# A change to a kernel

A Trainium2 kernel in raw Bass. Each change is traced through the code before it is run; then its result is given, and at the end why.

## The inputs

From the reference program:

~~~python
kernel_name = 'mk_vit_tower_postln_d1_tok_img512_r4_aa7d07'
~~~

The reference program's inputs, by name, type and shape:

~~~text
x: float32 [8, 32, 32, 29]
L0_tok_W: float32 [29, 128]
L0_attn_Wl: float32 [16, 128, 128]
L0_attn_bl: float32 [16, 128]
L0_attn_Wq: float32 [16, 128, 32]
L0_attn_Wk: float32 [16, 128, 32]
L0_attn_Wv: float32 [16, 128, 32]
L0_attn_Wo: float32 [128, 512]
L0_attn_bo: float32 [128]
L0_ffn_Wq: float32 [128, 1024]
L0_ffn_bq: float32 [1024]
L0_ffn_keys: float32 [8, 2, 64, 64]
L0_ffn_w_down: float32 [4096, 128]
L0_ffn_w_up: float32 [4096, 128]
~~~

## The kernel

This version passes the check below. Parts that the changes do not touch are left out, as marked.

~~~python
from contextlib import ExitStack
import concourse.bass as bass
import numpy as np
from concourse import mybir
from concourse.alu_op_type import AluOpType as ALU
F32 = mybir.dt.float32
BF16 = mybir.dt.bfloat16
F16 = mybir.dt.float16
I32 = mybir.dt.int32
U32 = mybir.dt.uint32
ACT = mybir.ActivationFunctionType
AX_X = mybir.AxisListType.X
P = 128
B, SEQ, FEAT, D = 8, 1024, 29, 128
HEADS, HD = 16, 32
HG = 4
GROUPS = HEADS // HG
QT = SEQ // P
POOL_HEADS = (3, 3)
CHUNK = 512
EPS = 1e-5
PARTS = 2
EXACT = 3 * HD
MAX_UNIT = 64.0
Q_STACK = (0, 1, 0)
K_STACK = (0, 0, 1)
RING = 4
UNITS = [(c, kt) for c in range(SEQ // CHUNK) for kt in range((c + 1) * CHUNK // P)]
PIECES = [(qt, tuple(range(h, h + n))) for qt in range(QT)
          for n in ((4, 4, 2, 2, 1, 1, 1, 1)[qt],) for h in range(0, HG, n)]
PIECE_SLOTS = {4: 3, 5: 4, 6: 4, 7: 4, 8: 3, 9: 2, 10: 2}
TOTAL1_AT = 0
VALUES_AT = 1
PROJECT_AT = 11
ROWS_AT = 10
TOTAL0_AT = 10
OUT_AT = 1
DEVIATE_AT = OUT_AT + 1
SCALE_AT = OUT_AT + 2
def pieces_at(u):
    first = sum(n for v, n in PIECE_SLOTS.items() if v < u)
    return PIECES[first:first + PIECE_SLOTS.get(u, 0)]
def unit_span(c, kt):
    q0 = max(CHUNK * c, P * kt)
    return q0, CHUNK * (c + 1) - q0
PROLOGUE_USES = (["fold0", "fold1", "bias", "outbias", "embed", "q", "k", "v"] + [("max",) + p for p in PIECES]
# ... lines 47 to 66 left out
def attention(nc, ins, h1, outer):
    ctx = outer.enter_context(ExitStack())
    def sb(name, shape, dt):
        return ctx.enter_context(nc.sbuf_tensor(name, shape, dt))
    def sem(name):
        return ctx.enter_context(nc.semaphore(name))
    wide = [ctx.enter_context(nc.psum_tensor(f"wide{i}", [P, SEQ], F32)) for i in range(2)]
    score = [ctx.enter_context(nc.psum_tensor(f"score{i}", [P, CHUNK], F32)) for i in range(2)]
    mixed = [ctx.enter_context(nc.psum_tensor(f"mixed{c}", [P, CHUNK], F32)) for c in range(2)]
# ... lines 76 to 82 left out
    ident = cst[:, 0, :]
# ... lines 84 to 105 left out
    stats = sb("stats", [P, QT, 6], F32)
    moments = sb("moments", [P, QT, 2], F32)
    rstd = sb("rstd", [P, QT], F32)
    eps = sb("eps", [P, 1], F32)
    passed = sem("passed")
# ... lines 111 to 134 left out
    LOADS_W, LOADS_C = 8, 3
    SETUP_OPS = 7
    STACK_INC = 16 * HG * 2 * len(Q_STACK)
    ROWS_INC = 16 * PARTS
# ... lines 139 to 141 left out
    def prologue_use(name):
        n = PROLOGUE_USES.index(name)
        return n % 2, n // 2
    def is_first(b):
        return isinstance(b, int) and b == 0
    def loop_use(b, g, name, last):
        n = len(PROLOGUE_USES) + uses[is_first(b), last].index((g, name))
        if is_first(b):
            return n % 2, n // 2
        return n % 2, b * (per_iter // 2) + (n + in_first - per_iter) // 2
    def image_of(b, g):
        return b if g == GROUPS - 1 else b - 1
    def using(b, g, name, last):
        return prologue_use(name) if b is None else loop_use(b, g, name, last)
    def wait_empty(eng, buf, k):
        eng.wait_ge(wide_free[buf], k)
    def wait_read(eng, buf, k):
        eng.wait_ge(wide_free[buf], k + 1)
    def operand(b, g, i):
        return "qk"[i] + ("1" if b is None and g == 1 else "")
    def ahead_of(b, g, step):
        if b is None:
            return g, g, g
        return GROUPS * b + g + step, (g + step) % GROUPS, (g + step) % 2
    def same_parity_before(b, g, step):
        return 0 if b is None else 2 * b + (g + step) // 2
    def add_up(eng, unit_engine, sem_done, b, g, u, h0, h1_):
# ... lines 169 to 187 left out
        else:
            eng.wait_ge(sem_done, RING + 12 * n + u)
            unit_engine.tensor_tensor(dst, dst, src, ALU.add).then_inc(sem_done, 1)
    def looped(eng, body):
        body(0, False)
        with eng.Fori(1, B - 1) as b:
            body(b, False)
        body(B - 1, True)
    block = ctx.enter_context(nc.Block())
    @block.sync
    def _(sp):
        sp.dma_start(wl, ins["Wl"].rearrange("h o i -> o h i")).then_inc(weights_loaded, 16)
        for j, name in enumerate(("Wq", "Wk", "Wv")):
            sp.dma_start(w3[:, j], ins[name].rearrange("h o d -> o h d")).then_inc(weights_loaded, 16)
        sp.dma_start(blT[:], ins["blT"]).then_inc(weights_loaded, 16)
        sp.dma_start(woT[:], ins["WoT"].rearrange("(g p) d -> p g d", p=P)).then_inc(weights_loaded, 16)
        sp.dma_start(bo[:], ins["bo"].rearrange("(a d) -> a d", a=1).broadcast_to([P, D])).then_inc(weights_loaded, 16)
        sp.dma_start(wtok[:], ins["Wtok"]).then_inc(weights_loaded, 16)
        sp.dma_start(cst[:], ins["cst"]).then_inc(consts_loaded, 16)
        sp.dma_start(peT[:], ins["peT"]).then_inc(consts_loaded, 16)
        sp.dma_start(peb[:], ins["pe"].rearrange("(t p) d -> p t d", p=P)).then_inc(consts_loaded, 16)
        sp.dma_start(x_next[:], ins["xT"][0]).then_inc(x_next_loaded, 16)
        def stack_parts(b, g, last):
            n, _gm, par = ahead_of(b, g, 2)
            if b is not None:
                sp.wait_ge(score_full, 48 * (GROUPS * b + g + 1))
            for part in range(PARTS):
                for i, plan in enumerate((Q_STACK, K_STACK)):
                    if part == 0:
                        sp.wait_ge(rounded, 2 * n + i + 1)
                    else:
                        wait_read(sp, *using(b, g, operand(b, g, i), last))
                    for row in [r for r in range(len(plan)) if plan[r] == part]:
                        for h in range(HG):
                            sp.dma_start(stack[par][i][HD * row:HD * row + HD, h, :],
                                         parts[i][HD * h:HD * h + HD, part, :]).then_inc(stacked[par], 16)
        def stack_rows(b, g, last):
            n, _gm, par = ahead_of(b, g, 1)
            for part in range(PARTS):
                if part == 0:
                    sp.wait_ge(rows_split, n + 1)
                else:
                    wait_read(sp, *using(b, g, "rows", last))
                dst = stack[par][0][EXACT + part:EXACT + part + 1, :, :].rearrange("o h (t q) -> o (h t) q", q=P)
                sp.dma_start(dst, neg_parts[:, part, :]).then_inc(rows_stacked, 16)
        def x_of(b):
            return ins["xT"][bass.ds(b, 1)].rearrange("o f s -> (o f) s") if not isinstance(b, int) else ins["xT"][b]
        stack_parts(None, 0, False)
        stack_rows(None, 0, False)
        stack_parts(None, 1, False)
        def body(b, last):
            for g in range(GROUPS):
                if not (last and g == GROUPS - 1):
                    stack_rows(b, g, last)
                if not (last and g >= GROUPS - 2):
                    stack_parts(b, g, last)
                if g == 0 and not last:
                    sp.dma_start(x_next[:], x_of(b + 1)).then_inc(x_next_loaded, 16)
                if g == 1:
                    sp.dma_start(x_here[:], x_of(b)).then_inc(x_here_loaded, 16)
        looped(sp, body)
    @block.tensor
    def _(pe):
# ... lines 251 to 277 left out
        def embed(b, g, last):
            buf, k = using(b, g, "embed", last)
            wait_empty(pe, buf, k)
            pe.wait_ge(x_next_loaded, 16 if b is None else 16 * (b + 2))
            for c in range(2):
                mm = nc.tensor.matmul(wide[buf][:, CHUNK * c:CHUNK * (c + 1)], wtok[:],
                                      x_next[:, CHUNK * c:CHUNK * (c + 1)], start=True, stop=True)
            mm.then_inc(wide_full[buf], 1)
# ... lines 286 to 322 left out
        def turn_maxima(b, g, last):
            buf, k = using(b, g, "rows", last)
            wait_empty(pe, buf, k)
            wait_read(pe, *using(b, g, ("max",) + PIECES[-2], last))
            wait_read(pe, *using(b, g, ("max",) + PIECES[-1], last))
            nc.tensor.transpose(wide[buf][0:HG * QT, 0:P], maxima[:].rearrange("p h t -> p (h t)"), ident)\
              .then_inc(wide_full[buf], 1)
# ... lines 330 to 358 left out
        def total(b, g, c, last):
            n = GROUPS * b + g
            buf, k = loop_use(b, g, f"total{c}", last)
            wait_empty(pe, buf, k)
            pe.wait_ge(pool_sums, RING + 12 * n + (4, 12)[c])
            pe.wait_ge(dve_sums, RING + 12 * n + (4, 12)[c])
            for h in range(HG):
                mm = nc.tensor.matmul(wide[buf][HD * h:HD * h + HD, 0:CHUNK], ones[:], sums[c][:, h, :],
                                      start=True, stop=True)
            mm.then_inc(wide_full[buf], 1)
# ... lines 369 to 389 left out
        def body(b, last):
            for g in range(GROUPS):
                one, two = not (last and g >= GROUPS - 1), not (last and g >= GROUPS - 2)
                for u in range(len(UNITS)):
                    todo = list(pieces_at(u)) if one else []
                    for h in range(HG):
                        key_scores(b, g, u, h)
                        if todo:
                            max_scores(b, g, todo.pop(0), last)
                    if u >= 1:
                        mix(b, g, u - 1)
                    if u == VALUES_AT and one:
                        project(b, g, 2, last)
                    if u == TOTAL1_AT and not (is_first(b) and g == 0):
                        total(b, g - 1, 1, last)
                    if u == OUT_AT and g == 0 and not is_first(b):
                        out_map(b, -1, last)
                    if u == PROJECT_AT and two:
                        if g == GROUPS - 2:
                            embed(b, g, last)
                        project(b, g, 0, last)
                        project(b, g, 1, last)
                    if u == ROWS_AT and one:
                        turn_maxima(b, g, last)
                    if u == TOTAL0_AT:
                        total(b, g, 0, last)
                mix(b, g, len(UNITS) - 1)
            if last:
                total(b, GROUPS - 1, 1, last)
                out_map(b, GROUPS - 1, last)
        looped(pe, body)
    @block.scalar
    def _(act):
        for half in range(2):
            buf, k = prologue_use(f"fold{half}")
            act.wait_ge(wide_full[buf], k + 1)
            src = wide[buf][:].rearrange("p (a r) -> p a r", a=2)[:, :, 0:384]\
                .rearrange("p a (h j d) -> p a h j d", h=4, j=3)
            for j in range(3):
                for a in range(2):
                    dst = wqkv[:, j, 256 * half + 128 * a:256 * half + 128 * (a + 1)]
                    final = j == 2 and a == 1
                    nc.scalar.copy(dst.rearrange("p (h d) -> p h d", h=4), src[:, a, :, j, :])\
                      .then_inc(wide_free[buf] if final else copied, 1)
        def round_operand(b, g, i, last):
            buf, k = using(b, g, operand(b, g, i), last)
            n, gm, _par = ahead_of(b, g, 2)
            if b is not None or g == 1:
                before = (g + 1) % 2
                act.wait_ge(stacked[before], STACK_INC * (1 + (0 if b is None else same_parity_before(b, g, 1))))
            act.wait_ge(wide_full[buf], k + 1)
            bcol = bias[:, i * GROUPS + gm:i * GROUPS + gm + 1]
            nc.scalar.activation(parts[i][:, 0, :], wide[buf][:], ACT.Identity, bias=bcol).then_inc(rounded, 1)
        def copy_values(b, g, last):
            buf, k = using(b, g, "v", last)
            _n, _gm, par = ahead_of(b, g, 1)
            act.wait_ge(wide_full[buf], k + 1)
            nc.scalar.copy(values[par][:].rearrange("p t c -> p (t c)"), wide[buf][:]).then_inc(wide_free[buf], 1)
        def deviate(b, g):
            act.wait_ge(moments_ready, 2 * QT * (image_of(b, g) + 1))
            nc.scalar.activation(rstd[:], moments[:, :, 1], ACT.Sqrt, bias=eps[:, 0:1]).then_inc(deviation, 1)
        wait_read(act, *prologue_use("bias"))
        for i in range(2):
            round_operand(None, 0, i, False)
        copy_values(None, 0, False)
        for i in range(2):
            round_operand(None, 1, i, False)
        def body(b, last):
            for g in range(GROUPS):
                n = GROUPS * b + g
                one, two = not (last and g >= GROUPS - 1), not (last and g >= GROUPS - 2)
                for u in range(len(UNITS)):
                    _q0, w = unit_span(*UNITS[u])
                    act.wait_ge(mixes, 12 * n + u + 1)
                    act.wait_ge(pool_sums, 12 * n + u + 1)
                    act.wait_ge(dve_sums, 12 * n + u + 1)
                    for h in range(HG):
                        act.wait_ge(score_full, 48 * n + HG * u + h + 1)
                        nc.scalar.activation(probs[u % RING][:, h, 0:w], score[h % 2][:, 0:w], ACT.Exp)\
                          .then_inc(exponentials, 1)
                    if u == VALUES_AT and one:
                        copy_values(b, g, last)
                    if u == DEVIATE_AT and g == 0 and not is_first(b):
                        deviate(b, -1)
                    if u == PROJECT_AT and two:
                        round_operand(b, g, 0, last)
                        round_operand(b, g, 1, last)
            if last:
                deviate(b, GROUPS - 1)
        looped(act, body)
    @block.gpsimd
    def _(pool):
        def body(b, last):
            for g in range(GROUPS):
                for u in range(len(UNITS)):
                    add_up(pool, nc.gpsimd, pool_sums, b, g, u, 0, POOL_HEADS[UNITS[u][0]])
        looped(pool, body)
    @block.vector
    def _(dve):
# ... lines 489 to 496 left out
        for par in range(2):
# ... lines 498 to 505 left out
        for g in range(GROUPS):
            nc.vector.tensor_scalar(bv_wide[:, g, :], bv_wide[:, g, :], bias[:, 2 * GROUPS + g:2 * GROUPS + g + 1],
                                    None, ALU.add).then_inc(bias_spread, 1)
        buf, k = prologue_use("outbias")
        dve.wait_ge(wide_full[buf], k + 1)
        dve.wait_ge(weights_loaded, 16 * LOADS_W)
        nc.vector.tensor_tensor(bo[:], bo[:], wide[buf][:, 0:D], ALU.add).then_inc(wide_free[buf], 1)
        wait_read(dve, buf, k)
        nc.vector.tensor_tensor(peb[:], peb[:], bo[:, None, :].broadcast_to([P, QT, D]), ALU.add)\
          .then_inc(setup_done, 1)
        dve.wait_ge(setup_done, SETUP_OPS)
        def add_positions(b, g, last):
            buf, k = using(b, g, "embed", last)
            dve.wait_ge(wide_full[buf], k + 1)
            nc.vector.tensor_tensor(h0T[:], wide[buf][:], peT[:], ALU.add).then_inc(wide_free[buf], 1)
        def low_part(b, g, i, last):
            buf, k = using(b, g, operand(b, g, i), last)
            n, gm, _par = ahead_of(b, g, 2)
            dve.wait_ge(rounded, 2 * n + i + 1)
            bcol = bias[:, i * GROUPS + gm:i * GROUPS + gm + 1]
            nc.vector.scalar_tensor_tensor(parts[i][:, 1, :], wide[buf][:], bcol, parts[i][:, 0, :], ALU.add,
                                           ALU.subtract).then_inc(wide_free[buf], 1)
        def piece_max(b, g, piece, last):
            qt, heads = piece
# ... lines 530 to 542 left out
        def split_maxima(b, g, last):
            buf, k = using(b, g, "rows", last)
            n = ahead_of(b, g, 1)[0]
            src = wide[buf][0:HG * QT, 0:P]
            dve.wait_ge(wide_full[buf], k + 1)
            if b is not None:
                dve.wait_ge(rows_stacked, ROWS_INC * n)
            nc.vector.tensor_scalar(neg_parts[:, 0, :], src, -1.0 / MAX_UNIT, None, ALU.mult).then_inc(rows_split, 1)
            dve.wait_ge(rows_split, n + 1)
            nc.vector.scalar_tensor_tensor(neg_parts[:, 1, :], src, -1.0 / MAX_UNIT, neg_parts[:, 0, :],
                                           ALU.mult, ALU.subtract).then_inc(wide_free[buf], 1)
        def normalise(b, g, c, last):
            n = GROUPS * b + g
            buf, k = loop_use(b, g, f"total{c}", last)
            dve.wait_ge(wide_full[buf], k + 1)
            nc.vector.reciprocal(recip[:], wide[buf][:, 0:CHUNK]).then_inc(wide_free[buf], 1)
            wait_read(dve, buf, k)
            nc.vector.tensor_tensor(catT[:, g % GROUPS, CHUNK * c:CHUNK * (c + 1)], mixed[c][:], recip[:], ALU.mult)\
              .then_inc(mixed_free[c], 1)
        def centre(b, g, last):
# ... lines 563 to 565 left out
            nc.vector.tensor_tensor(y[:].rearrange("p t d -> p (t d)"), wide[buf][:],
                                    peb[:].rearrange("p t d -> p (t d)"), ALU.add).then_inc(wide_free[buf], 1)
            wait_read(dve, buf, k)
            for t in range(QT):
                nc.vector.bn_stats(stats[:, t, :], y[:, t, :]).then_inc(moments_ready, 1)
            dve.wait_ge(moments_ready, 2 * QT * image + QT)
            dve.sem_inc(passed, 1)
            for t in range(QT):
                nc.vector.bn_aggr(moments[:, t, :], stats[:, t, :]).then_inc(moments_ready, 1)
            dve.wait_ge(moments_ready, 2 * QT * (image + 1))
            nc.vector.tensor_tensor(y[:], y[:], moments[:, :, 0:1].broadcast_to([P, QT, D]), ALU.subtract)\
              .then_inc(centred, 1)
        def scale(b, g):
            image = image_of(b, g)
            dve.wait_ge(deviation, image + 1)
            nc.vector.reciprocal(rstd[:], rstd[:]).then_inc(rstd_ready, 1)
            dve.wait_ge(centred, image + 1)
            dve.wait_ge(rstd_ready, image + 1)
            dst = h1[:, QT * image:QT * (image + 1), :] if isinstance(image, int) else h1[:, bass.ds(image * QT, QT), :]
            nc.vector.tensor_tensor(dst, y[:], rstd[:, :, None].broadcast_to([P, QT, D]), ALU.mult).then_inc(normed, 1)
            dve.wait_ge(normed, image + 1)
        add_positions(None, 0, False)
# ... lines 588 to 594 left out
        def body(b, last):
            for g in range(GROUPS):
                one, two = not (last and g >= GROUPS - 1), not (last and g >= GROUPS - 2)
                for u in range(len(UNITS)):
                    for piece in (pieces_at(u) if one else ()):
                        piece_max(b, g, piece, last)
                    if u >= 1:
                        add_up(dve, nc.vector, dve_sums, b, g, u - 1, POOL_HEADS[UNITS[u - 1][0]], HG)
                    if u == TOTAL1_AT and not (is_first(b) and g == 0):
                        normalise(b, g - 1, 1, last)
                    if u == OUT_AT and g == 0 and not is_first(b):
                        centre(b, -1, last)
                    if u == SCALE_AT and g == 0 and not is_first(b):
                        scale(b, -1)
                    if u == PROJECT_AT and two:
                        if g == GROUPS - 2:
                            add_positions(b, g, last)
                        low_part(b, g, 0, last)
                        low_part(b, g, 1, last)
                    if u == ROWS_AT and one:
                        split_maxima(b, g, last)
                    if u == TOTAL0_AT:
                        normalise(b, g, 0, last)
                add_up(dve, nc.vector, dve_sums, b, g, len(UNITS) - 1, POOL_HEADS[-1], HG)
            if last:
                normalise(b, GROUPS - 1, 1, last)
                centre(b, GROUPS - 1, last)
                scale(b, GROUPS - 1)
        looped(dve, body)
    return ctx
def piece_column(qt, x):
    return (P, 2 * P, CHUNK, CHUNK, 0, 0, 0, 0)[qt] * x
TILES = B * SEQ // P
KEYS, TOPK, FH = 64, 8, 8
EXPERTS = KEYS * KEYS
BLOCKS = EXPERTS // P
SLOTS = 2 * FH
CHOSEN = FH * TOPK
CANDS = 20
HALF = P // 2
BANK_PAIRS = CHUNK // (2 * BLOCKS)
BANKS = HALF // BANK_PAIRS
BIAS_PARTS = 3
SCALE = float(2 ** 14)
FLOOR = 12582912.0
def candidates(a, b, out):
    rows = lambda lo, hi, n: a[:, :, lo:hi, None].broadcast_to([P, FH, hi - lo, n])
    cols = lambda n, m: b[:, :, None, 0:n].broadcast_to([P, FH, m, n])
    at = lambda lo, m, n: out[:, :, lo:lo + m * n].rearrange("p h (m n) -> p h m n", m=m)
    return [(rows(0, 1, 8), cols(8, 1), at(0, 1, 8)), (rows(1, 2, 4), cols(4, 1), at(8, 1, 4)),
            (rows(2, 4, 2), cols(2, 2), at(12, 2, 2)), (rows(4, 8, 1), cols(1, 4), at(16, 4, 1))]
def feed_forward(nc, ins, h1, out, outer):
    ctx = outer.enter_context(ExitStack())
    def sb(name, shape, dt):
        return ctx.enter_context(nc.sbuf_tensor(name, shape, dt))
    def sem(name):
        return ctx.enter_context(nc.semaphore(name))
    def psum(name, shape):
        return ctx.enter_context(nc.psum_tensor(name, shape, F32))
# ... lines 654 to 657 left out
    up_ps = psum("up_ps", [P, CHUNK])
# ... lines 659 to 670 left out
    ident, iota = cst[:, 0, :], cst[:, 1, :]
# ... lines 672 to 680 left out
    codes = sb("codes", [P, FH, CANDS], F32)
    best = sb("best", [P, FH, TOPK], F32)
    place = sb("place", [P, FH, TOPK], U32)
    placef = sb("placef", [P, FH, TOPK], F32)
    below_max = sb("below_max", [P, FH, TOPK], F32)
    expo = sb("expo", [P, FH, TOPK], F32)
    denom = sb("denom", [P, FH], F32)
    match = sb("match", [P, CANDS, CHOSEN], F32)
    expert = sb("expert", [P, CHOSEN], F32)
    choice = sb("choice", [P, 3, CHOSEN], F32)
    turned16 = sb("turned16", [P, 2, HALF], F16)
    weight16 = sb("weight16", [P, 2, HALF], F16)
    row_hot = sb("row_hot", [P, P, HALF], F16)
    block_hot = sb("block_hot", [P, BLOCKS, HALF], F16)
    sided = sb("sided", [P, 2, 2, BLOCKS, HALF], F16)
    vals = sb("vals", [P, BLOCKS, P], F32)
    y = sb("y_ffn", [P, D], F32)
    stats = sb("stats_ffn", [P, 6], F32)
    moments = sb("moments_ffn", [P, 2], F32)
    rstd = sb("rstd_ffn", [P, 1], F32)
    result = [sb(f"result{i}", [P, D], F32) for i in range(2)]
    passed = sem("passed_ffn")
    small_loaded = sem("small_loaded")
# ... lines 704 to 718 left out
    coding = sem("coding")
    lowered = sem("lowered")
    matching = sem("matching")
    exponed = sem("exponed")
    deciding = sem("deciding")
# ... lines 724 to 726 left out
    built = sem("built")
    inner_full = sem("inner_full")
    rectified = sem("rectified")
    weight_full = sem("weight_full")
    weighted = sem("weighted")
    up_full = sem("up_full")
    added = sem("added")
    moments_done = sem("moments_done")
    deviated = sem("deviated")
    inverted = sem("inverted")
    finished = sem("finished")
    stored = [sem(f"stored{i}") for i in range(2)]
    DECIDE = 7
    def looped(eng, body):
        with eng.Fori(0, TILES // 2 - 2) as pair:
            for par in range(2):
                body(2 * pair + par, pair, par, 3)
        for i in range(TILES - 4, TILES):
            body(i, i // 2, i % 2, min(3, TILES - 1 - i))
    block = ctx.enter_context(nc.Block())
    @block.sync
    def _(sp):
        sp.dma_start(wqT, ins["WqT_ffn"]).then_inc(small_loaded, 16)
        sp.dma_start(keysT, ins["keysT"]).then_inc(small_loaded, 16)
        sp.dma_start(bqT, ins["bqT"]).then_inc(small_loaded, 16)
        sp.dma_start(cst[:], ins["cst_ffn"]).then_inc(small_loaded, 16)
        sp.dma_start(down[:], ins["downT"].rearrange("d (n e) -> d n e", e=P)).then_inc(down_loaded, 16)
        sp.wait_ge(bias_parts, 4)
        for part in range(BIAS_PARTS):
            sp.dma_start(bkey[part:part + 1, :], bkey_row[:, part, :]).then_inc(bias_loaded, 16)
        sp.wait_ge(key_folded, 2)
        sp.dma_start(up[:], ins["up"].rearrange("(n e) d -> e n d", e=P)).then_inc(up_loaded, 16)
        def body(i, pair, par, ahead):
            sp.wait_ge(finished, i + 1)
            dst = out[bass.ds(i, 1)] if not isinstance(i, int) else out[i:i + 1]
            sp.dma_start(dst.rearrange("o p d -> (o p) d"), result[par][:]).then_inc(stored[par], 16)
        looped(sp, body)
        for par in range(2):
            sp.wait_ge(stored[par], 16 * (TILES // 2 + 1))
    @block.tensor
    def _(pe):
# ... lines 768 to 772 left out
        flat = weight_ps[:].rearrange("p a b -> p (a b)")
# ... lines 774 to 780 left out
        def turn_tokens(j, par):
            pe.wait_ge(x_copied, j + 1)
            pe.wait_ge(keys_ready, j)
            nc.tensor.transpose(key_ps[:, 0:P], xs[par][:], ident).then_inc(x_turned, 1)
        def score_keys(j, par):
            pe.wait_ge(xT_ready, j + 1)
            for c in range(2):
                cols = slice(CHUNK * c, CHUNK * (c + 1))
                nc.tensor.matmul(key_ps[:, cols], xT[par][:], wkey[:, cols], start=True, stop=False)
                mm = nc.tensor.matmul(key_ps[:, cols], ones16[:], bkey[:, cols], start=False, stop=True)
            mm.then_inc(keys_scored, 1)
        def turn_choices(j):
            pe.wait_ge(deciding, DECIDE * (j + 1))
            pe.wait_ge(low_ready, j)
            for k in range(3):
                for side in range(2):
                    mm = nc.tensor.matmul(turn_ps[CHOSEN * side:CHOSEN * (side + 1), HALF * k:HALF * (k + 1)],
                                          choice[:, k, :], ident[:, HALF * side:HALF * (side + 1)],
                                          start=True, stop=True)
            mm.then_inc(choices_turned, 1)
        def inner(i, par):
            for k in range(BANKS):
                pe.wait_ge(rectified, BANKS * i + k + 1)
                for n in range(4 * k, 4 * k + 4):
                    mm = nc.tensor.matmul(inner_ps[:, k % 2, P * (n % 4):P * (n % 4 + 1)], down[:, n, :], xT[par][:],
                                          start=True, stop=True)
                mm.then_inc(inner_full, 1)
        def expert_weights(i):
            for k in range(BANKS):
                if k % (BANKS // 2) == 0:
                    pe.wait_ge(built, 5 * i + 4 + k // (BANKS // 2))
                pe.wait_ge(weighted, BANKS * i + k + 1)
                for s in range(BANK_PAIRS):
                    t = BANK_PAIRS * k + s
                    for part in range(2):
                        mm = nc.tensor.matmul(weight_ps[:, k % 2, 2 * BLOCKS * s:2 * BLOCKS * (s + 1)],
                                              row_hot[:, :, t], sided[:, part, :, :, t],
                                              start=(part == 0), stop=(part == 1))
                mm.then_inc(weight_full, 1)
        def up_product(i):
            pe.wait_ge(weighted, 2 + BANKS * (i + 1))
            pe.wait_ge(added, i + 1)
            for n in range(BLOCKS):
                mm = nc.tensor.matmul(up_ps[:, 0:D], vals[:, n, :], up[:, n, :],
                                      start=(n == 0), stop=(n == BLOCKS - 1))
            mm.then_inc(up_full, 1)
        for j in range(2):
            turn_tokens(j, j)
            score_keys(j, j)
        pe.wait_ge(down_loaded, 16)
        inner(0, 0)
        turn_choices(0)
        turn_tokens(2, 0)
        score_keys(2, 0)
        pe.wait_ge(up_loaded, 16)
        def body(i, pair, par, ahead):
            expert_weights(i)
            if ahead:
                turn_choices(i + 1)
            up_product(i)
            if ahead:
                inner(i + 1, 1 - par)
            if ahead == 3:
                turn_tokens(i + 3, 1 - par)
                score_keys(i + 3, 1 - par)
        looped(pe, body)
    @block.scalar
    def _(act):
        act.wait_ge(key_folded, 1)
        nc.scalar.copy(wkey[:], key_ps[:]).then_inc(key_copied, 1)
        def copy_tokens(j, par):
            act.wait_ge(x_turned, j + 1)
            nc.scalar.copy(xT[par][:], key_ps[:, 0:P]).then_inc(xT_ready, 1)
        def copy_keys(j):
            act.wait_ge(topped, 2 * j)
            act.wait_ge(keys_scored, j + 1)
            nc.scalar.copy(keyscore[:].rearrange("p s n -> p (s n)"), key_ps[:]).then_inc(keys_ready, 1)
        def exponentiate(j):
            act.wait_ge(lowered, j + 1)
            act.wait_ge(deciding, DECIDE * j)
            nc.scalar.activation(expo[:], below_max[:], ACT.Exp).then_inc(exponed, 1)
        def copy_choices(j):
            act.wait_ge(built, 5 * j)
            act.wait_ge(choices_turned, j + 1)
            nc.scalar.copy(turned16[:].rearrange("p a t -> p (a t)"), turn_ps[:, 0:2 * HALF]).then_inc(turned_ready, 1)
            nc.scalar.copy(weight16[:, 0, :], turn_ps[:, 2 * HALF:3 * HALF]).then_inc(turned_ready, 1)
        def rectify(i):
            for k in range(BANKS):
                act.wait_ge(inner_full, BANKS * i + k + 1)
                nc.scalar.activation(vals[:, 4 * k:4 * k + 4, :].rearrange("p n t -> p (n t)"), inner_ps[:, k % 2, :],
                                     ACT.Relu, scale=1.0 / SCALE).then_inc(rectified, 1)
        def deviate(i):
            act.wait_ge(moments_done, 2 * (i + 1))
            nc.scalar.activation(rstd[:], moments[:, 1:2], ACT.Sqrt, bias=eps[:, 0:1]).then_inc(deviated, 1)
        for j in range(2):
            copy_tokens(j, j)
            copy_keys(j)
        rectify(0)
        exponentiate(0)
        copy_choices(0)
        copy_tokens(2, 0)
        copy_keys(2)
        exponentiate(1)
        def body(i, pair, par, ahead):
            if ahead:
                copy_choices(i + 1)
                rectify(i + 1)
            if ahead >= 2:
                exponentiate(i + 2)
            if ahead == 3:
                copy_tokens(i + 3, 1 - par)
                copy_keys(i + 3)
            deviate(i)
        looped(act, body)
    @block.gpsimd
    def _(pool):
        def copy_x(j, par, late):
            if late:
                pool.wait_ge(x_turned, j - 1)
                pool.sem_inc(passed, 1)
            src = h1[:, bass.ds(j, 1), :] if not isinstance(j, int) else h1[:, j:j + 1, :]
            nc.gpsimd.tensor_copy(xs[par][:, None, :], src).then_inc(x_copied, 1)
        def decode(j):
            pool.wait_ge(topped, 2 * (j + 1))
            pool.sem_inc(passed, 1)
            nc.gpsimd.tensor_copy(ranksf[:], ranks[:]).then_inc(coding, 1)
            pool.wait_ge(coding, 3 * j + 1)
            pool.sem_inc(passed, 1)
            nc.gpsimd.tensor_scalar(ranksf[:, :, 0, :], ranksf[:, :, 0, :], float(KEYS), None, ALU.mult)\
              .then_inc(coding, 1)
            pool.wait_ge(coding, 3 * j + 2)
            ops = candidates(ranksf[:, :, 0, :], ranksf[:, :, 1, :], codes)
            for a, b, o in ops:
                last = nc.gpsimd.tensor_tensor(o, a, b, ALU.add)
            last.then_inc(coding, 1)
            pool.wait_ge(picked, 2 * (j + 1))
            pool.wait_ge(exponed, j)
            nc.gpsimd.tensor_tensor(below_max[:], best[:], best[:, :, 0:1].broadcast_to([P, FH, TOPK]),
                                    ALU.subtract).then_inc(lowered, 1)
            nc.gpsimd.tensor_copy(placef[:], place[:]).then_inc(matching, 1)
            pool.wait_ge(matching, 3 * j + 1)
            pool.wait_ge(deciding, DECIDE * j)
            pool.sem_inc(passed, 1)
            flat = placef[:].rearrange("p h k -> p (h k)")
            for c in range(CANDS):
                last = nc.gpsimd.tensor_scalar(match[:, c, :], flat, float(c), None, ALU.is_equal)
            last.then_inc(matching, 1)
            pool.wait_ge(matching, 3 * j + 2)
            pool.wait_ge(coding, 3 * j + 3)
            view = match[:].rearrange("p c (h k) -> p c h k", h=FH)
            per_cand = codes[:].rearrange("p h c -> p c h")[:, :, :, None].broadcast_to([P, CANDS, FH, TOPK])
            nc.gpsimd.tensor_tensor(view, view, per_cand, ALU.mult).then_inc(matching, 1)
        copy_x(0, 0, False)
        copy_x(1, 1, False)
        pool.wait_ge(ffn_setup, 5)
        decode(0)
        copy_x(2, 0, True)
        decode(1)
        def body(i, pair, par, ahead):
            if ahead == 3:
                copy_x(i + 3, 1 - par, True)
            if ahead >= 2:
                decode(i + 2)
        looped(pool, body)
    @block.vector
    def _(dve):
        dve.sem_inc(rectified, 2)
        dve.sem_inc(weighted, 2)
        dve.sem_inc(added, 1)
        for par in range(2):
            dve.sem_inc(stored[par], 16)
        nc.vector.memset(ones16[:], 1.0).then_inc(ffn_setup, 1)
        nc.vector.memset(eps[:], EPS).then_inc(ffn_setup, 1)
        nc.vector.memset(bkey[:], 0.0).then_inc(ffn_setup, 1)
        dve.wait_ge(ffn_setup, 3)
        dve.wait_ge(small_loaded, 16 * 4)
        nc.vector.tensor_copy(numbers[:], iota[:, :, None].broadcast_to([P, P, HALF])).then_inc(ffn_setup, 1)
        dve.wait_ge(key_folded, 2)
        src = weight_ps[0:1, :, :].rearrange("p a b -> p (a b)")
        nc.vector.tensor_copy(bkey_row[:, 0, :], src).then_inc(bias_parts, 1)
        dve.wait_ge(bias_parts, 1)
        nc.vector.tensor_tensor(bkey_rest[:], src, bkey_row[:, 0, :], ALU.subtract).then_inc(bias_parts, 1)
        dve.wait_ge(bias_parts, 2)
        nc.vector.tensor_copy(bkey_row[:, 1, :], bkey_rest[:]).then_inc(bias_parts, 1)
        dve.wait_ge(bias_parts, 3)
        nc.vector.tensor_tensor(bkey_row[:, 2, :], bkey_rest[:], bkey_row[:, 1, :], ALU.subtract)\
          .then_inc(bias_parts, 1)
        dve.wait_ge(bias_parts, 4)
        nc.vector.memset(sided[:], 0.0).then_inc(ffn_setup, 1)
        dve.wait_ge(ffn_setup, 5)
        def search(j):
            dve.wait_ge(keys_ready, j + 1)
            dve.wait_ge(matching, 3 * j)
            dve.sem_inc(passed, 1)
            for s in range(SLOTS):
                last = nc.vector.max(tops[:, s // 2, s % 2, :], keyscore[:, s, :])
            last.then_inc(topped, 1)
            dve.wait_ge(topped, 2 * j + 1)
            dve.sem_inc(passed, 1)
            for s in range(SLOTS):
                last = nc.vector.max_index(ranks[:, s // 2, s % 2, :], tops[:, s // 2, s % 2, :], keyscore[:, s, :])
            last.then_inc(topped, 1)
            for a, b, o in candidates(tops[:, :, 0, :], tops[:, :, 1, :], cand):
                last = nc.vector.tensor_tensor(o, a, b, ALU.add)
            last.then_inc(summed, 1)
            dve.wait_ge(summed, j + 1)
            dve.sem_inc(passed, 1)
            for h in range(FH):
                last = nc.vector.max(best[:, h, :], cand[:, h, :])
            last.then_inc(picked, 1)
            dve.wait_ge(picked, 2 * j + 1)
            dve.sem_inc(passed, 1)
            for h in range(FH):
                last = nc.vector.max_index(place[:, h, :], best[:, h, :], cand[:, h, :])
            last.then_inc(picked, 1)
        def decide(j, step):
            n = DECIDE * j
            if step == 0:
                dve.wait_ge(matching, 3 * (j + 1))
                nc.vector.tensor_reduce(expert[:], match[:].rearrange("p c x -> p x c"), AX_X, ALU.add)\
                  .then_inc(deciding, 1)
            if step == 1:
                dve.wait_ge(exponed, j + 1)
                nc.vector.tensor_reduce(denom[:], expo[:], AX_X, ALU.add).then_inc(deciding, 1)
            if step == 2:
                dve.wait_ge(deciding, n + 1)
                dve.wait_ge(choices_turned, j)
                nc.vector.tensor_scalar(choice[:, 1, :], expert[:], 1.0 / P, 0.5 - 0.5 / P, ALU.mult, ALU.subtract)\
                  .then_inc(deciding, 1)
            if step == 3:
                dve.wait_ge(deciding, n + 2)
                nc.vector.reciprocal(denom[:], denom[:]).then_inc(deciding, 1)
            if step == 4:
                dve.wait_ge(deciding, n + 3)
                nc.vector.tensor_scalar(choice[:, 1, :], choice[:, 1, :], FLOOR, FLOOR, ALU.add, ALU.subtract)\
                  .then_inc(deciding, 1)
            if step == 5:
                dve.wait_ge(deciding, n + 4)
                nc.vector.scalar_tensor_tensor(choice[:, 2, :].rearrange("p (h k) -> p h k", h=FH), expo[:], SCALE,
                                               denom[:, :, None].broadcast_to([P, FH, TOPK]), ALU.mult, ALU.mult)\
                  .then_inc(deciding, 1)
            if step == 6:
                dve.wait_ge(deciding, n + 5)
                nc.vector.scalar_tensor_tensor(choice[:, 0, :], choice[:, 1, :], -float(P), expert[:],
                                               ALU.mult, ALU.add).then_inc(deciding, 1)
        def low_parts(j):
            dve.wait_ge(turned_ready, 2 * (j + 1))
            nc.vector.tensor_tensor(weight16[:, 1, :], turn_ps[:, 2 * HALF:3 * HALF], weight16[:, 0, :],
                                    ALU.subtract).then_inc(low_ready, 1)
        def build_blocks(j):
            nc.vector.tensor_tensor(block_hot[:], numbers[:, 0:BLOCKS, :],
                                    turned16[:, 1, None, :].broadcast_to([P, BLOCKS, HALF]), ALU.is_equal)\
              .then_inc(built, 1)
            dve.wait_ge(low_ready, j + 1)
            dve.wait_ge(built, 5 * j + 1)
            for side in range(2):
                rows = slice(CHOSEN * side, CHOSEN * (side + 1))
                shape = [CHOSEN, 2, BLOCKS, HALF]
                nc.vector.tensor_tensor(sided[rows, :, side, :, :], block_hot[rows, None, :, :].broadcast_to(shape),
                                        weight16[rows, :, None, :].broadcast_to(shape), ALU.mult).then_inc(built, 1)
        def build_rows(half):
            cols = slice(HALF // 2 * half, HALF // 2 * (half + 1))
            nc.vector.tensor_tensor(row_hot[:, :, cols], numbers[:, :, cols],
                                    turned16[:, 0, None, cols].broadcast_to([P, P, HALF // 2]), ALU.is_equal)\
              .then_inc(built, 1)
        def weigh(i, k):
            dve.wait_ge(rectified, 2 + BANKS * i + BANKS)
            dve.wait_ge(weight_full, BANKS * i + k + 1)
            v = vals[:].rearrange("p n (s t) -> p s n t", s=2)[:, :, :, BANK_PAIRS * k:BANK_PAIRS * (k + 1)]
            nc.vector.tensor_tensor(v, weight_ps[:, k % 2, :].rearrange("p (t s n) -> p s n t", s=2, n=BLOCKS), v,
                                    ALU.mult).then_inc(weighted, 1)
        def moments_of(i):
            dve.wait_ge(up_full, i + 1)
            here = h1[:, bass.ds(i, 1), :] if not isinstance(i, int) else h1[:, i:i + 1, :]
            nc.vector.tensor_tensor(y[:, None, :], up_ps[:, None, 0:D], here, ALU.add).then_inc(added, 1)
            dve.wait_ge(added, i + 2)
            nc.vector.bn_stats(stats[:], y[:]).then_inc(moments_done, 1)
            dve.wait_ge(moments_done, 2 * i + 1)
            dve.sem_inc(passed, 1)
            nc.vector.bn_aggr(moments[:], stats[:]).then_inc(moments_done, 1)
        def finish(i, pair, par):
            dve.wait_ge(deviated, i + 1)
            nc.vector.reciprocal(rstd[:], rstd[:]).then_inc(inverted, 1)
            dve.wait_ge(inverted, i + 1)
            dve.wait_ge(stored[par], 16 * (pair + 1))
            nc.vector.tensor_scalar(result[par][:], y[:], moments[:, 0:1], rstd[:, 0:1], ALU.subtract, ALU.mult)\
              .then_inc(finished, 1)
            dve.wait_ge(finished, i + 1)
        def weigh_and_decide(i, ahead, finish_before):
            for k in range(BANKS):
                if ahead >= 1:
                    weigh(i + 1, k)
                if k == 1 and finish_before is not None:
                    finish(*finish_before)
                if ahead >= 2 and k < DECIDE:
                    decide(i + 2, k)
        search(0)
        for step in range(DECIDE):
# ... lines 1079 to 1084 left out
        weigh_and_decide(-1, 3, None)
        def body(i, pair, par, ahead):
            if ahead >= 2:
                search(i + 2)
            if ahead:
                low_parts(i + 1)
                build_blocks(i + 1)
                build_rows(0)
            moments_of(i)
            if ahead:
                build_rows(1)
            weigh_and_decide(i, ahead, (i, pair, par))
        looped(dve, body)
    return ctx
def positions():
    position = np.arange(SEQ * 2, dtype=np.float32)[:, None]
    div_term = np.exp(np.arange(0, D, 2, dtype=np.float32) * (-np.log(10000.0) / D)).astype(np.float32)
    pe = np.zeros((SEQ * 2, D), dtype=np.float32)
    pe[:, 0::2] = np.sin(position * div_term)
    pe[:, 1::2] = np.cos(position * div_term)
    return pe[:SEQ]
FFN_INS = ["WqT_ffn", "keysT", "bqT", "cst_ffn", "downT", "up"]
ATT_INS = ["xT", "Wtok", "Wl", "blT", "Wq", "Wk", "Wv", "WoT", "bo", "pe", "peT", "cst"]
def host_arrays(**a):
    def lay(x):
        return np.ascontiguousarray(x)
    above = np.triu(np.full((P, P), -1e30, np.float32), 1)
    pe = positions()
    return {
# ... lines 1114 to 1124 left out
        "cst_ffn": lay(np.stack([np.eye(P, dtype=np.float32), np.tile(np.arange(P, dtype=np.float32), (P, 1))], 1)),
# ... lines 1126 to 1129 left out
def vit_layer(nc, ins, out):
    with ExitStack() as ctx:
        h1 = ctx.enter_context(nc.sbuf_tensor("h1", [P, TILES, D], F32))
        with ExitStack() as first:
            attention(nc, ins, h1, first)
        with ExitStack() as second:
            feed_forward(nc, ins, h1, out, second)
def kernel(**inputs):
# ... lines 1138 to 1143 left out
    for name, a in host_arrays(**inputs).items():
        arrays[f"in_{name}_dram"] = a
        ins[name] = nc.dram_tensor(f"in_{name}_dram", a.shape, _mybir.dt.from_np(a.dtype), kind="ExternalInput").ap()
    out = nc.dram_tensor("out_dram", (TILES, P, D), _mybir.dt.float32, kind="ExternalOutput").ap()
# ... lines 1148 to 1151 left out
~~~

## The check

Each version is built for the chip and then run in the instruction-level simulator with its race detector on. The run must end, and the outputs must be finite and agree with the reference within bounds. A version can fail by a data race, a semaphore race, a deadlock, NaN or inf, wrong values, a read of memory that it has not written, or a refusal by the build. The simulator fills memory that was never written with NaN and refuses most reads of bytes that still belong to an earlier tile.

## Change 1, to the kernel above

~~~diff
--- before.py
+++ after.py
@@ -694,7 +694,6 @@
     block_hot = sb("block_hot", [P, BLOCKS, HALF], F16)
     sided = sb("sided", [P, 2, 2, BLOCKS, HALF], F16)
     vals = sb("vals", [P, BLOCKS, P], F32)
-    y = sb("y_ffn", [P, D], F32)
     stats = sb("stats_ffn", [P, 6], F32)
     moments = sb("moments_ffn", [P, 2], F32)
     rstd = sb("rstd_ffn", [P, 1], F32)
@@ -730,13 +729,12 @@
     weight_full = sem("weight_full")
     weighted = sem("weighted")
     up_full = sem("up_full")
-    added = sem("added")
     moments_done = sem("moments_done")
     deviated = sem("deviated")
     inverted = sem("inverted")
     finished = sem("finished")
     stored = [sem(f"stored{i}") for i in range(2)]
-    DECIDE = 7
+    DECIDE, MATCH = 6, 8
     def looped(eng, body):
         with eng.Fori(0, TILES // 2 - 2) as pair:
             for par in range(2):
@@ -757,7 +755,7 @@
         sp.wait_ge(key_folded, 2)
         sp.dma_start(up[:], ins["up"].rearrange("(n e) d -> e n d", e=P)).then_inc(up_loaded, 16)
         def body(i, pair, par, ahead):
-            sp.wait_ge(finished, i + 1)
+            sp.wait_ge(finished, i + 2)
             dst = out[bass.ds(i, 1)] if not isinstance(i, int) else out[i:i + 1]
             sp.dma_start(dst.rearrange("o p d -> (o p) d"), result[par][:]).then_inc(stored[par], 16)
         looped(sp, body)
@@ -805,8 +803,8 @@
                     mm = nc.tensor.matmul(inner_ps[:, k % 2, P * (n % 4):P * (n % 4 + 1)], down[:, n, :], xT[par][:],
                                           start=True, stop=True)
                 mm.then_inc(inner_full, 1)
-        def expert_weights(i):
-            for k in range(BANKS):
+        def expert_weights(i, banks):
+            for k in banks:
                 if k % (BANKS // 2) == 0:
                     pe.wait_ge(built, 5 * i + 4 + k // (BANKS // 2))
                 pe.wait_ge(weighted, BANKS * i + k + 1)
@@ -819,10 +817,12 @@
                 mm.then_inc(weight_full, 1)
         def up_product(i):
             pe.wait_ge(weighted, 2 + BANKS * (i + 1))
-            pe.wait_ge(added, i + 1)
+            pe.wait_ge(finished, i + 1)
+            here = h1[:, bass.ds(i, 1), :] if not isinstance(i, int) else h1[:, i:i + 1, :]
+            nc.tensor.matmul(up_ps[:, 0:D], ident, here.rearrange("p o d -> p (o d)"), start=True, stop=False)
             for n in range(BLOCKS):
                 mm = nc.tensor.matmul(up_ps[:, 0:D], vals[:, n, :], up[:, n, :],
-                                      start=(n == 0), stop=(n == BLOCKS - 1))
+                                      start=False, stop=(n == BLOCKS - 1))
             mm.then_inc(up_full, 1)
         for j in range(2):
             turn_tokens(j, j)
@@ -831,10 +831,12 @@
         inner(0, 0)
         turn_choices(0)
         turn_tokens(2, 0)
-        score_keys(2, 0)
         pe.wait_ge(up_loaded, 16)
         def body(i, pair, par, ahead):
-            expert_weights(i)
+            expert_weights(i, range(2))
+            if ahead >= 2:
+                score_keys(i + 2, par)
+            expert_weights(i, range(2, BANKS))
             if ahead:
                 turn_choices(i + 1)
             up_product(i)
@@ -842,7 +844,6 @@
                 inner(i + 1, 1 - par)
             if ahead == 3:
                 turn_tokens(i + 3, 1 - par)
-                score_keys(i + 3, 1 - par)
         looped(pe, body)
     @block.scalar
     def _(act):
@@ -879,9 +880,10 @@
         exponentiate(0)
         copy_choices(0)
         copy_tokens(2, 0)
-        copy_keys(2)
         exponentiate(1)
         def body(i, pair, par, ahead):
+            if ahead >= 2:
+                copy_keys(i + 2)
             if ahead:
                 copy_choices(i + 1)
                 rectify(i + 1)
@@ -889,7 +891,6 @@
                 exponentiate(i + 2)
             if ahead == 3:
                 copy_tokens(i + 3, 1 - par)
-                copy_keys(i + 3)
             deviate(i)
         looped(act, body)
     @block.gpsimd
@@ -918,18 +919,28 @@
             nc.gpsimd.tensor_tensor(below_max[:], best[:], best[:, :, 0:1].broadcast_to([P, FH, TOPK]),
                                     ALU.subtract).then_inc(lowered, 1)
             nc.gpsimd.tensor_copy(placef[:], place[:]).then_inc(matching, 1)
-            pool.wait_ge(matching, 3 * j + 1)
+            pool.wait_ge(matching, MATCH * j + 1)
             pool.wait_ge(deciding, DECIDE * j)
             pool.sem_inc(passed, 1)
             flat = placef[:].rearrange("p h k -> p (h k)")
             for c in range(CANDS):
                 last = nc.gpsimd.tensor_scalar(match[:, c, :], flat, float(c), None, ALU.is_equal)
             last.then_inc(matching, 1)
-            pool.wait_ge(matching, 3 * j + 2)
+            pool.wait_ge(matching, MATCH * j + 2)
             pool.wait_ge(coding, 3 * j + 3)
             view = match[:].rearrange("p c (h k) -> p c h k", h=FH)
             per_cand = codes[:].rearrange("p h c -> p c h")[:, :, :, None].broadcast_to([P, CANDS, FH, TOPK])
             nc.gpsimd.tensor_tensor(view, view, per_cand, ALU.mult).then_inc(matching, 1)
+            done = MATCH * j + 3
+            for n in (10, 5, 2):
+                pool.wait_ge(matching, done)
+                nc.gpsimd.tensor_tensor(match[:, 0:n, :], match[:, 0:n, :], match[:, n:2 * n, :], ALU.add)\
+                  .then_inc(matching, 1)
+                done = done + 1
+            pool.wait_ge(matching, done)
+            nc.gpsimd.tensor_tensor(match[:, 0, :], match[:, 0, :], match[:, 1, :], ALU.add).then_inc(matching, 1)
+            pool.wait_ge(matching, done + 1)
+            nc.gpsimd.tensor_tensor(expert[:], match[:, 0, :], match[:, 4, :], ALU.add).then_inc(matching, 1)
         copy_x(0, 0, False)
         copy_x(1, 1, False)
         pool.wait_ge(ffn_setup, 5)
@@ -946,7 +957,7 @@
     def _(dve):
         dve.sem_inc(rectified, 2)
         dve.sem_inc(weighted, 2)
-        dve.sem_inc(added, 1)
+        dve.sem_inc(finished, 1)
         for par in range(2):
             dve.sem_inc(stored[par], 16)
         nc.vector.memset(ones16[:], 1.0).then_inc(ffn_setup, 1)
@@ -970,7 +981,7 @@
         dve.wait_ge(ffn_setup, 5)
         def search(j):
             dve.wait_ge(keys_ready, j + 1)
-            dve.wait_ge(matching, 3 * j)
+            dve.wait_ge(matching, MATCH * j)
             dve.sem_inc(passed, 1)
             for s in range(SLOTS):
                 last = nc.vector.max(tops[:, s // 2, s % 2, :], keyscore[:, s, :])
@@ -996,31 +1007,27 @@
         def decide(j, step):
             n = DECIDE * j
             if step == 0:
-                dve.wait_ge(matching, 3 * (j + 1))
-                nc.vector.tensor_reduce(expert[:], match[:].rearrange("p c x -> p x c"), AX_X, ALU.add)\
-                  .then_inc(deciding, 1)
-            if step == 1:
                 dve.wait_ge(exponed, j + 1)
                 nc.vector.tensor_reduce(denom[:], expo[:], AX_X, ALU.add).then_inc(deciding, 1)
-            if step == 2:
-                dve.wait_ge(deciding, n + 1)
+            if step == 1:
+                dve.wait_ge(matching, MATCH * (j + 1))
                 dve.wait_ge(choices_turned, j)
                 nc.vector.tensor_scalar(choice[:, 1, :], expert[:], 1.0 / P, 0.5 - 0.5 / P, ALU.mult, ALU.subtract)\
                   .then_inc(deciding, 1)
+            if step == 2:
+                dve.wait_ge(deciding, n + 1)
+                nc.vector.reciprocal(denom[:], denom[:]).then_inc(deciding, 1)
             if step == 3:
                 dve.wait_ge(deciding, n + 2)
-                nc.vector.reciprocal(denom[:], denom[:]).then_inc(deciding, 1)
+                nc.vector.tensor_scalar(choice[:, 1, :], choice[:, 1, :], FLOOR, FLOOR, ALU.add, ALU.subtract)\
+                  .then_inc(deciding, 1)
             if step == 4:
                 dve.wait_ge(deciding, n + 3)
-                nc.vector.tensor_scalar(choice[:, 1, :], choice[:, 1, :], FLOOR, FLOOR, ALU.add, ALU.subtract)\
+                nc.vector.scalar_tensor_tensor(choice[:, 2, :].rearrange("p (h k) -> p h k", h=FH), expo[:], SCALE,
+                                               denom[:, :, None].broadcast_to([P, FH, TOPK]), ALU.mult, ALU.mult)\
                   .then_inc(deciding, 1)
             if step == 5:
                 dve.wait_ge(deciding, n + 4)
-                nc.vector.scalar_tensor_tensor(choice[:, 2, :].rearrange("p (h k) -> p h k", h=FH), expo[:], SCALE,
-                                               denom[:, :, None].broadcast_to([P, FH, TOPK]), ALU.mult, ALU.mult)\
-                  .then_inc(deciding, 1)
-            if step == 6:
-                dve.wait_ge(deciding, n + 5)
                 nc.vector.scalar_tensor_tensor(choice[:, 0, :], choice[:, 1, :], -float(P), expert[:],
                                                ALU.mult, ALU.add).then_inc(deciding, 1)
         def low_parts(j):
@@ -1051,10 +1058,8 @@
                                     ALU.mult).then_inc(weighted, 1)
         def moments_of(i):
             dve.wait_ge(up_full, i + 1)
-            here = h1[:, bass.ds(i, 1), :] if not isinstance(i, int) else h1[:, i:i + 1, :]
-            nc.vector.tensor_tensor(y[:, None, :], up_ps[:, None, 0:D], here, ALU.add).then_inc(added, 1)
-            dve.wait_ge(added, i + 2)
-            nc.vector.bn_stats(stats[:], y[:]).then_inc(moments_done, 1)
+            dve.sem_inc(passed, 1)
+            nc.vector.bn_stats(stats[:], up_ps[:, 0:D]).then_inc(moments_done, 1)
             dve.wait_ge(moments_done, 2 * i + 1)
             dve.sem_inc(passed, 1)
             nc.vector.bn_aggr(moments[:], stats[:]).then_inc(moments_done, 1)
@@ -1063,9 +1068,8 @@
             nc.vector.reciprocal(rstd[:], rstd[:]).then_inc(inverted, 1)
             dve.wait_ge(inverted, i + 1)
             dve.wait_ge(stored[par], 16 * (pair + 1))
-            nc.vector.tensor_scalar(result[par][:], y[:], moments[:, 0:1], rstd[:, 0:1], ALU.subtract, ALU.mult)\
+            nc.vector.tensor_scalar(result[par][:], up_ps[:, 0:D], moments[:, 0:1], rstd[:, 0:1], ALU.subtract, ALU.mult)\
               .then_inc(finished, 1)
-            dve.wait_ge(finished, i + 1)
         def weigh_and_decide(i, ahead, finish_before):
             for k in range(BANKS):
                 if ahead >= 1:
~~~

### Trace

1. The hunks, in order.
 - `y_ffn` (512 B per partition) and semaphore `added` are dropped.
 - `DECIDE` goes from 7 to 6, and `MATCH = 8` is new.
 - SP waits `finished` at i + 2.
 - `expert_weights` takes a bank range.
 - `up_product` waits `finished`, and an identity matmul over `h1` opens the `up_ps` group.
 - `score_keys` (PE) and `copy_keys` (ACT) move from the end of body i-1 to body i.
 - `decode` uses `MATCH` and gains five Pool adds in `match`, the last writing `expert`.
 - `dve.sem_inc(finished, 1)` replaces the one on `added`.
 - `search` waits `MATCH * j`.
 - `decide` loses its reduction and is renumbered.
 - `bn_stats` and the final `tensor_scalar` read `up_ps`.
 - The last wait in `finish` goes.

2. Constants. BLOCKS = 4096/128 = 32, BANK_PAIRS = 512/64 = 8, BANKS = 64/8 = 8. The six `decide` steps fit `k < DECIDE` within eight banks. SBUF use falls.

3. Does `matching` rise by 8 per tile? Copy 1, compares 1, multiply 1, loop adds 3, two final adds 2: total 8. For j = 0 the waits before the adds are 3, 4, 5, 6, 7, and `expert` brings 8. For j = 63 they are 507 to 511, ending at 512. Each add waits for its predecessor's completion, which meets the Trainium skill's warning that consecutive Pool instructions do not order the Q7 cores.

4. Is the tree complete? Rows 0:10 += 10:20, 0:5 += 5:10, 0:2 += 2:4, row 0 += row 1, then `expert` = row 0 + row 4. All 20 rows enter once. In-place operands coincide exactly, and the other source is disjoint. One row per column is nonzero, so the sum equals the old reduction. All operands are in SBUF and legal on Pool.

5. Can Pool overwrite `expert` while DVE still reads tile j-1? `pool.wait_ge(deciding, DECIDE * j)` precedes the compares; 6j means all six steps of every earlier tile are complete. `match` and `placef` reuse is covered by `MATCH * j + 1`, which counts every earlier Pool increment. The multiply's read of `codes` is covered by the wait on 8j+3.

6. The renumbered `decide`, n = 6j. Step 0 writes `denom` (n+1), step 1 `choice[1]` (n+2), step 2 waits n+1 and inverts `denom` (n+3), step 3 waits n+2 and floors (n+4), step 4 waits n+3, step 5 waits n+4. Each wait names the producer's count. Step 0 no longer follows `matching`; could it overwrite a `denom` still being read by step 4 of tile j-1? It waits `exponed` j+1, and `exponentiate(j)` itself waited `deciding` 6j, so that read is complete. Step 1 waits `choices_turned` j before rewriting `choice`; later steps follow it. `turn_choices` waits 6(j+1), all steps.

7. Moved keys: coverage. The prologue turns tiles 0, 1, 2 and scores 0, 1. Body 0 scores 2 and turns 3; body 30 scores 32 and turns 33; body 60 scores 62 and turns 63; body 61 (ahead 2) scores 63. ACT's `copy_keys` follows the same indices. Parity: (i+2) % 2 = par, so `xT[par]` is right; it was filled by `copy_tokens(i+2, par)` in body i-1, and the next writer of that buffer follows `inner(i+2, par)`.

8. Is `key_ps` protected? `score_keys(j)` waits `xT_ready` j+1, after ACT has read the transpose. `turn_tokens(i+3)` waits `keys_ready` i+3, which is `copy_keys(i+2)`. `keyscore` is protected by `topped` 2j.

9. Deadlock at the start? PE reaches `score_keys(2)` after two banks, needing `weighted` 2 (the initial increment) and `built` 4. It then needs `xT_ready` 3, from ACT's `copy_tokens(2)` in its prologue. ACT next runs `exponentiate(1)`, needing `lowered` 2 and `deciding` 6; neither needs tile 2's keys. Then `copy_keys(2)` meets PE's result, and DVE's `search(2)` follows. The DVE prologue body is partly left out, but it must build tile 0 and search tile 1 before `weigh_and_decide(-1, ...)`.

10. Deadlock in a middle trip, i = 30? PE's bank 2 now stands behind `score_keys(32)`, which needs `copy_tokens(32)` in ACT body 29. Ahead of that is `exponentiate(31)`, needing `decode(31)` as far as `lowered`, hence `search(31)` at the head of DVE body 29. That search needs `copy_keys(31)` at the head of ACT body 29, from PE body 29. DVE blocks on `weigh(30, 2)` only later in body 29. `finish(29)` sits at k == 1, and `deviate(29)` follows `copy_tokens(32)`, whose inputs are already in motion. No cycle appears. At i = 62 and 63 the guarded moves vanish on both engines.

11. `finished` arithmetic. It starts at 1; `finish(i)` makes it i+2, which SP awaits. `up_product(i)` waits i+1: 1 at the first trip, 31 at i = 30 (after `finish(29)`), 64 at i = 63 (after `finish(62)`). `finish(i-1)` runs at k == 1 in DVE body i-1, before the later weigh banks `up_product(i)` also needs, so this adds no circle. `finish(0)` requires `up_full` 1, hence the initial increment, so two increments cannot compete for one wait.

12. Is `up_ps` read while PE writes it? `bn_stats` waits `up_full` i+1, and `finish(i)` comes later on DVE behind `deviated`. PE's next write waits for that finish. The tensor occupies a full 2 KiB bank. The Trainium skill allows VectorE PSUM reads with one PSUM tensor input; both instructions have one, and the scalars are in SBUF.

13. The removed wait in `finish`: could `stats`, `moments` or `rstd` be overwritten early? `moments_of(i+1)` waits `up_full` i+2, and that `up_product` waited `finished` i+2, the completion of `finish(i)`. `deviate(i+1)` follows `moments_done`. `result[par]` keeps its `stored` wait. That chain replaces the deleted line.

14. The accumulation: `start=True` on the identity matmul over columns 0:D clears the bank's bits and overwrites; the 32 following matmuls have `start=False` on the same columns and accumulate, as the Trainium skill describes. `ident.T @ here` is `here` in fp32, unscaled; SCALE is cancelled in `rectify`, so the sum equals the old `y`. `here` is [128, 128], one tile's row. Its first PE read follows the attention block, whose `h1` Pool's `copy_x(0, 0, False)` also reads with no wait of its own.

15. Forecast: no fault found. The riskiest access is DVE's longer hold on `up_ps`, closed by `pe.wait_ge(finished, i + 1)`; next is the moved `score_keys`, whose waits form no cycle. The remaining doubt is the partly omitted DVE prologue and the register-indexed moving operand on PE. A pass is expected.

Verdict before the run: it passes the check (chance of passing: 85 in 100).

### Result

The version passed the check.

## Why change 1 passed

A near version was refused by the build:

~~~text
ValueError: I-11565: Engine Pool is invalid for TensorScalarPtr instruction. Must be DVE. A scalar_tensor_tensor runs only on the Vector engine (DVE), and the compiler refuses the program. Use nc.vector.scalar_tensor_tensor
  line 1137, in vit_layer: feed_forward(nc, ins, h1, out, second)
  line 896, in feed_forward: @block.gpsimd
  line 944, in _: decode(0)
  line 927, in decode: last = nc.gpsimd.scalar_tensor_tensor(
~~~

From that version to this one:

~~~diff
--- before.py
+++ after.py
@@ -735,5 +735,5 @@
     finished = sem("finished")
     stored = [sem(f"stored{i}") for i in range(2)]
-    DECIDE, MATCH = 6, 7
+    DECIDE, MATCH = 6, 8
     def looped(eng, body):
         with eng.Fori(0, TILES // 2 - 2) as pair:
@@ -921,13 +921,16 @@
             nc.gpsimd.tensor_copy(placef[:], place[:]).then_inc(matching, 1)
             pool.wait_ge(matching, MATCH * j + 1)
-            pool.wait_ge(coding, 3 * j + 3)
             pool.wait_ge(deciding, DECIDE * j)
             pool.sem_inc(passed, 1)
+            flat = placef[:].rearrange("p h k -> p (h k)")
             for c in range(CANDS):
-                last = nc.gpsimd.scalar_tensor_tensor(
-                    match[:, c, :].rearrange("p (h k) -> p h k", h=FH), placef[:], float(c),
-                    codes[:, :, c:c + 1].broadcast_to([P, FH, TOPK]), ALU.is_equal, ALU.mult)
+                last = nc.gpsimd.tensor_scalar(match[:, c, :], flat, float(c), None, ALU.is_equal)
             last.then_inc(matching, 1)
-            done = MATCH * j + 2
+            pool.wait_ge(matching, MATCH * j + 2)
+            pool.wait_ge(coding, 3 * j + 3)
+            view = match[:].rearrange("p c (h k) -> p c h k", h=FH)
+            per_cand = codes[:].rearrange("p h c -> p c h")[:, :, :, None].broadcast_to([P, CANDS, FH, TOPK])
+            nc.gpsimd.tensor_tensor(view, view, per_cand, ALU.mult).then_inc(matching, 1)
+            done = MATCH * j + 3
             for n in (10, 5, 2):
                 pool.wait_ge(matching, done)
~~~

The easiest place to break is the rebuilt one-hot decode on Pool. The near version fused compare and multiply into `nc.gpsimd.scalar_tensor_tensor(`, and the build refused it: "A scalar_tensor_tensor runs only on the Vector engine (DVE)". That rule comes from the message. The passing version keeps two operations that the kernel already ran on Pool: `nc.gpsimd.tensor_scalar(match[:, c, :], flat, float(c), None, ALU.is_equal)` and `nc.gpsimd.tensor_tensor(view, view, per_cand, ALU.mult)`.

The split costs one more increment, so `MATCH` goes from 7 to 8 and `done` starts at `MATCH * j + 3`. Per tile: copy 1, compares 1, multiply 1, loop adds 3, last adds 2, total 8. Each stage waits for the previous count, and `codes` is read only after `pool.wait_ge(coding, 3 * j + 3)`. DVE reads `expert` after `MATCH * (j + 1)`; Pool rewrites it only after `pool.wait_ge(deciding, DECIDE * j)`.

The other risk is `up_ps`, now read by `bn_stats` and by the final `tensor_scalar`. `pe.wait_ge(finished, i + 1)`, with the initial `dve.sem_inc(finished, 1)`, holds PE's next write until `finish(i-1)` has completed. That also covers the wait removed from the end of `finish`.

The trace in hindsight. The forecast was right. Steps 3 to 5 close the decode, where step 4 calls the added operands "legal on Pool"; steps 11 to 13 close `up_ps` and the `finished` count. The counts recompute: 8 per tile, 512 after 64 tiles, `finished` 64 at the last `up_product`. Step 5 is wrong about `placef`: the copy into it is issued before the wait on `MATCH * j + 1` and itself makes that count, so its reuse is covered by the previous `decode`, which waited for its compares at `MATCH * (j - 1) + 2`. Step 4 should say that at most one row per column is nonzero, since a code may be 0; the sum is the same. Step 9 rested partly on the DVE prologue, some of whose lines are left out. Step 14 supported its point about the first PE read of `h1` by the existing Pool read, not by a wait of PE's own. The result settles, for the simulator, the doubts about that prologue and the register-indexed `here` operand of the identity matmul; nothing is shown for the chip, not run.

To carry over. When elementwise work moves to or is fused on Pool, check that the builder allows that very instruction there, then recount the semaphore increments per tile against every wait that uses the constant.
